# A change to a kernel

A Trainium2 kernel in raw Bass. Each change is traced through the code before it is run; then its result is given, and at the end why.

## The inputs

From the reference program:

~~~python
kernel_name = 'mk_adj_resnorm_d2_adj_r2_e32a69'
~~~

The reference program's inputs, by name, type and shape:

~~~text
x: float32 [4096, 256]
adj: bool [4096, 4096]
L0_gnn_masked_x: float32 [4096, 256]
L0_gnn_Wlq: float32 [256, 256]
L0_gnn_Wlk: float32 [256, 256]
L0_gnn_Wlv: float32 [256, 256]
L0_gnn_blv: float32 [256]
L0_gnn_Wgq: float32 [256, 256]
L0_gnn_Wgk: float32 [256, 256]
L0_gnn_Wgv: float32 [256, 256]
L0_gnn_bgv: float32 [256]
L0_gnn_Wes: float32 [256, 1]
L0_gnn_Wev: float32 [256, 256]
L0_gnn_bev: float32 [256]
L1_gnn_Wq: float32 [256, 256]
L1_gnn_Wk: float32 [256, 256]
L1_gnn_Wv: float32 [256, 256]
~~~

## The kernel

This version passes the check below. Parts that the changes do not touch are left out, as marked.

~~~python
from contextlib import ExitStack
import concourse.bass as bass
from concourse import mybir
F32 = mybir.dt.float32
F32R = mybir.dt.float32r
BF16 = mybir.dt.bfloat16
U8 = mybir.dt.uint8
U16 = mybir.dt.uint16
ALU = mybir.AluOpType
ACT = mybir.ActivationFunctionType
AX = mybir.AxisListType
P = 128
N = 4096
D = 256
H = D // P
TILES = N // P
PAIRS = TILES // 2
CHUNK = 1024
CHUNKS = N // CHUNK
BANK = 512
GROUP = 4
GROUPS = TILES // GROUP
RING = 3
SLAB = 4
SCALE = float(D) ** -0.5
EPS = 1e-5
MASKED = (-1e9, -1e30)
FLOOR = -1e29
TINY = 1e-30
# ... lines 30 to 35 stand in the diff
        self.layer, self.pair, self.par = layer, pair, par
        self.n = pair * 2 + (TILES * layer + par)
        self.m = pair + PAIRS * layer
    def after(self, k):
        q = self.par + k
        return Tile(self.layer, self.pair + q // 2, q % 2)
    def loads(self, dmas=1):
        return (self.m + 1) * (16 * dmas)
    def layer_loads(self, dmas=1):
        return (self.pair + 1) * (16 * dmas)
class Unit:
    def __init__(self, layer, i, b):
# ... lines 48 to 53 stand in the diff
    if layer == 0:
        body(0)
    with eng.Fori(1 - layer, count) as i:
        body(i)
def wait_used(eng, sem, value):
    if not isinstance(value, int) or value > 0:
        eng.wait_ge(sem, value)
def steps(eng, layer, step):
    first = Tile(layer, 0, 0)
    step(None, first, first.after(1))
    def body(pair):
        for par in range(2):
            cur = Tile(layer, pair, par)
            step(cur, cur.after(1), cur.after(2))
    loop(eng, layer, PAIRS - 1, body)
# ... lines 69 to 76 stand in the diff
            step(u.after(), u)
    loop(eng, layer, UNITS // BODY - 1, body)
    for b in range(BODY):
        u = Unit(layer, UNITS // BODY - 1, b)
        step(u.after() if b < BODY - 1 else None, u)
def adj_resnorm(nc, a, out):
    with ExitStack() as ctx:
        def sem(name):
            return ctx.enter_context(nc.semaphore(name))
        size = {F32: 4, F32R: 4, BF16: 2, U8: 1, U16: 2}
        top = [-(-nc.sbuf_base // 32) * 32]
        def place(name, shape, dt, at=None):
            nbytes = size[dt]
            for d in shape[1:]:
                nbytes *= d
            where = top if at is None else at
            t = nc.alloc_sbuf_tensor_at(name, shape, dt, offset=where[0])
            where[0] += -(-nbytes // 32) * 32
            return t
# ... lines 96 to 99 left out
        probs_at = list(top)
# ... lines 101 to 116 left out
        w_q = place("w_q", [P, 2, H, D], F32R)
# ... lines 118 to 135 left out
        w_v = place("w_v", [P, 2, H, D], F32R, probs_at)
        slab = place("slab", [P, 2, SLAB, D], F32, probs_at)
        x_hi = place("x_hi", [P, 2, H, UNIT * P], F32R, probs_at)
# ... lines 139 to 148 stand in the diff
        x_bar = place("x_bar", [P, H, P], F32, ring_at)
        gk = place("gk", [P, H, P], F32, ring_at)
        x_total = place("x_total", [P, H], F32, ring_at)
        ones_f = place("ones_f", [P, P], F32, ring_at)
        raw = {w: place(f"raw_{w}", [P, H, D], F32, values_at)
               for w in ("Wlq", "Wlk", "Wgq", "Wlv", "Wev", "Wq", "Wk", "Wv")}
        wlq_t = place("wlq_t", [P, H, D], F32, values_at)
        wlk_t = place("wlk_t", [P, H, D], F32, values_at)
        def psum(name, cols):
            return ctx.enter_context(nc.psum_tensor(name, [P, cols], F32))
        ps_scores = [psum(f"ps_scores{i}", CHUNK) for i in range(2)]
# ... lines 160 to 174 stand in the diff
        rows_res_in = [[sem(f"rows_res_in{l}{i}") for i in range(2)] for l in range(2)]
        adj_in = [sem(f"adj_in{i}") for i in range(2)]
        adj_t_in = [sem(f"adj_t_in{c}") for c in range(CHUNKS)]
        stored = [sem(f"stored{i}") for i in range(2)]
        const_set = sem("const_set")
        ident_set = sem("ident_set")
        ones_set = sem("ones_set")
# ... lines 182 to 185 left out
        setup_mm = sem("setup_mm")
        setup_hi = sem("setup_hi")
        setup_lo = sem("setup_lo")
        xt_mm = sem("xt_mm")
        xt_hi = sem("xt_hi")
        xt_lo = sem("xt_lo")
        keys_hi_set = sem("keys_hi_set")
        keys_lo_set = sem("keys_lo_set")
# ... lines 194 to 200 stand in the diff
        rt_mm = sem("rt_mm")
        rt_hi = sem("rt_hi")
        rt_lo = sem("rt_lo")
# ... lines 204 to 208 left out
        global_dot = sem("global_dot")
        edge_dot = sem("edge_dot")
        scores_mm = sem("scores_mm")
        mask_set = sem("mask_set")
# ... lines 213 to 218 left out
        pv_mm = sem("pv_mm")
        sums_used = sem("sums_used")
        out_read = sem("out_read")
# ... lines 222 to 225 left out
        def f32(t):
            return t.bitcast(F32)
        block = ctx.enter_context(nc.Block())
        @block.sync
# ... lines 230 to 242 stand in the diff
                    if g >= 2:
                        sp.wait_ge(xt_mm, UNITS * layer + SLAB // UNIT * (g - 1))
                    if layer == 1:
                        for par in range(2):
                            sp.wait_ge(stored[par], 16 * (SLAB // 2) * (g + 1))
                    sp.dma_start(slab[:, g % 2], view[g]).then_inc(slab_in[g % 2], 16)
            def load_rows_q(t):
                if t.layer == 0:
                    rows = masked_x[bass.ds(t.pair * (2 * P), 2 * P), :].rearrange("(t p) d -> p t d", p=P)
                else:
                    rows = x1_pairs[bass.ds(t.pair * P, P), :].rearrange("p (t d) -> p t d", d=D)
                sp.dma_start(rows_q[:], rows).then_inc(rows_q_in, 16)
            def load_rows_res(t):
                s = rows_res_in[t.layer][t.par]
                if t.layer == 0:
                    sp.dma_start(rows_max[:, t.par], masked_x[bass.ds(t.n * P, P), :]).then_inc(s, 16)
                    sp.dma_start(rows_res[:, t.par], x[bass.ds(t.n * P, P), :]).then_inc(s, 16)
# ... lines 260 to 262 left out
            def load_adj(t):
                sp.dma_start(adj8[:, t.par * N:(t.par + 1) * N], a["adj"][bass.ds(t.n * P, P), :]
                             ).then_inc(adj_in[t.par], 16)
            def load_adj_t(t, c):
                sp.dma_start_transpose(adj8.bitcast(U16)[:, c * CHUNK:(c + 1) * CHUNK],
                                       adj16[c * CHUNK:(c + 1) * CHUNK, bass.ds(t.pair * P, P)]
# ... lines 269 to 291 stand in the diff
                if far is not None and cur is not None and far.layer != cur.layer:
                    sp.wait_ge(w1_out, 32)
                    sp.wait_ge(q_mm, PAIRS)
                    sp.dma_start(f32(w_q[:]).rearrange(flat), w1_kept[1]).then_inc(w_q1_in, 16)
            flat = "p k h d -> p (k h d)"
# ... lines 297 to 312 stand in the diff
            first = Tile(1, 0, 0)
            sp.wait_ge(pt_mm, (TILES - 1) * GROUPS)
            sp.dma_start(f32(w_v[:]).rearrange(flat), w1_kept[0]).then_inc(w_v1_in, 16)
            load_slabs(1, x1, TILES // SLAB)
            load_rows_res(first)
            steps(sp, 1, step)
        @block.gpsimd
        def _(pool):
            nc.gpsimd.memset(ident[:], 0.0).then_inc(const_set, 1)
            pool.wait_ge(const_set, 1)
# ... lines 323 to 332 stand in the diff
                wait_used(pool, stored[t.par], t.loads() - 16)
                pool.wait_ge(var_step, t.n + 1)
                nc.gpsimd.tensor_tensor(rstd[:], var_eps[:], minus_half[:], ALU.pow)
                pool.drain()
                nc.gpsimd.tensor_scalar(out_rows[:, t.par], rows_res[:, t.par], mean_var[:, t.par, 0:1], rstd[:],
                                        ALU.subtract, ALU.mult).then_inc(normed, 1)
# ... lines 339 to 343 left out
                nc.gpsimd.dma_start(to, out_rows[:, t.par]).then_inc(stored[t.par], 16)
            def step(cur, nxt, far):
# ... lines 346 to 355 left out
            for par in range(2):
                pool.wait_ge(stored[par], 2 * 16 * PAIRS)
        @block.tensor
        def _(pe):
            def split_mm(dst, lhs, rhs, start=True, stop=True):
                terms = [(h, i, j) for h in range(H) for i, j in ((0, 0), (0, 1), (1, 0))]
                for n, (h, i, j) in enumerate(terms):
                    last = nc.tensor.matmul(dst, lhs(i, h), rhs(j, h), start=start and n == 0,
                                            stop=stop and n == len(terms) - 1)
                return last
            def transpose_w(dst, w):
                for h in range(H):
                    for k in range(H):
# ... lines 369 to 406 stand in the diff
                        last = nc.tensor.transpose(ps_t[t.slot][:, (h * UNIT + b) * P:(h * UNIT + b + 1) * P], rows,
# ... lines 408 to 424 stand in the diff
                    key_transposes(t)
                if v is not None:
                    value_product(v)
            def query_transposes(t):
                pe.wait_ge(rows_q_in, t.loads())
                for h in range(H):
                    for par in range(2):
                        last = nc.tensor.transpose(ps_proj[:, (2 * h + par) * P:(2 * h + par + 1) * P],
                                                   rows_q[:, par, h * P:(h + 1) * P], ident[:])
                last.then_inc(rt_mm, 1)
            def query_product(t):
                pe.wait_ge(rt_lo, t.m + 1)
                for half in range(H):
                    last = split_mm(ps_proj[:, half * 2 * P:(half + 1) * 2 * P],
                                    lambda k, h: w_q[:, k, h, half * P:(half + 1) * P],
                                    lambda k, h: r_split[:, k, h])
                last.then_inc(q_mm, 1)
            def edge_values(t):
                pe.wait_ge(q_lo, t.m + 1)
                for par in range(2):
                    last = split_mm(ps_proj[:, par * D:(par + 1) * D],
                                    lambda k, h: r_split[:, k, h, par * P:(par + 1) * P],
                                    lambda k, h: w_ev[:, k, h])
                last.then_inc(edge_mm, 1)
            def scores(t, c):
                dst = ps_scores[c % 2]
                for h in range(H):
                    for k, keys in ((0, keys_hi), (0, keys_lo), (1, keys_hi)):
                        for b in range(CHUNK // BANK):
                            col = c * CHUNK + b * BANK
                            last = nc.tensor.matmul(dst[:, b * BANK:(b + 1) * BANK], q_split[:, k, h, t.par * P:(t.par + 1) * P],
# ... lines 456 to 458 left out
                last.then_inc(scores_mm, 1)
            def prob_transposes(t, g):
                if g % 2 == 0:
                    pe.wait_ge(exped, t.n * CHUNKS + (g // 2 + 1))
                for b in range(GROUP):
                    col = (g * GROUP + b) * P
                    last = nc.tensor.transpose(ps_t[g % 2][:, b * P:(b + 1) * P], probs[:, t.par, col:col + P],
                                               ident[:])
                last.then_inc(pt_mm, 1)
            def values_product(t, g):
                for b in range(GROUP):
                    j, sl = g * GROUP + b, slice(b * P, (b + 1) * P)
                    nc.tensor.matmul(ps_out[:], pt_hi[:, g % RING, sl], values[:, j, :],
                                     start=j == 0, stop=False, skip_group_check=True)
# ... lines 473 to 487 stand in the diff
                        if c == 0:
                            pe.wait_ge(q_lo, nxt.m + 1)
                        if cur is not None or c >= 2 or nxt.layer:
# ... lines 491 to 502 stand in the diff
                        if g == 1 and far is not None and far.par == 0:
                            if far.layer != cur.layer:
                                pe.wait_ge(w_q1_in, 16)
# ... lines 506 to 534 stand in the diff
                steps(pe, layer, step)
        @block.scalar
# ... lines 537 to 567 stand in the diff
                        act.wait_ge(adj_in[t.par], t.layer_loads())
                    src = adj8[:, t.par * N + c * CHUNK:t.par * N + (c + 1) * CHUNK]
# ... lines 570 to 572 left out
                nc.scalar.activation(mask[:, c], src, ACT.Copy, scale=-MASKED[t.layer], bias=MASKED[t.layer]
                                     ).then_inc(mask_set, 1)
            def next_mask(t, c):
                act.wait_ge(masked, t.n * CHUNKS + (c + 1 - CHUNKS))
                mask_chunk(t, c)
            def exp_chunk(t, c):
                if c == 0:
                    act.wait_ge(max_set, t.n + 1)
                    wait_used(act, sums_used, t.n - 1)
                    if t.layer == 0:
                        nc.scalar.activation(ge_exp[:, t.par], row_max[:, t.par, 4:6], ACT.Exp,
                                             bias=neg_max[:, t.par:t.par + 1], accum_out=sums[:, t.par, 4:5])
                chunk = probs[:, t.par, c * CHUNK:(c + 1) * CHUNK]
                nc.scalar.activation(chunk, chunk, ACT.Exp, bias=neg_max[:, t.par:t.par + 1],
                                     accum_out=sums[:, t.par, c:c + 1]).then_inc(exped, 1)
            def query_rows_hi(t):
                act.wait_ge(rt_mm, t.m + 1)
                hi(r_split[:, 0], ps_proj[:]).then_inc(rt_hi, 1)
            def query_hi(t):
                act.wait_ge(q_mm, t.m + 1)
                hi(q_split[:, 0], ps_proj[:]).then_inc(q_hi, 1)
# ... lines 594 to 607 stand in the diff
                    next_mask(far, 0)
# ... lines 609 to 615 stand in the diff
                    next_mask(far, 2)
                if cur is not None:
                    prob_hi(cur, 2)
                if masks:
                    next_mask(far, 3)
                if cur is not None:
                    prob_hi(cur, 3)
# ... lines 623 to 628 left out
                if nxt is not None:
                    exp_chunk(nxt, 1)
                if cur is not None:
                    for g in range(5, GROUPS):
                        prob_hi(cur, g)
                if cur is not None and nxt is None and cur.layer == 0:
                    for c in range(CHUNKS):
# ... lines 636 to 644 stand in the diff
                steps(act, layer, step)
        @block.vector
        def _(dve):
            def lo(dst, src, hi_half):
                return nc.vector.tensor_tensor(dst, src, f32(hi_half), ALU.subtract)
            dve.wait_ge(setup_mm, 1)
# ... lines 651 to 692 stand in the diff
            def row_dots(t):
                dve.wait_ge(rows_q_in, t.loads())
                wait_used(dve, exped, t.n * CHUNKS + (1 - 2 * CHUNKS))
                for k, vec, dot in ((0, u_bc, global_dot), (1, wes_bc, edge_dot)):
                    nc.vector.tensor_tensor_reduce(out=dot_out[:], in0=rows_q[:, t.par], in1=vec[:], scale=1.0,
                                                   scalar=0.0, op0=ALU.mult, op1=ALU.add,
                                                   accum_out=row_max[:, t.par, 4 + k:5 + k]).then_inc(dot, 1)
                    dve.wait_ge(dot, t.n + 1)
            def query_rows_lo(t):
                dve.wait_ge(rt_hi, t.m + 1)
                lo(r_split[:, 1], ps_proj[:], r_split[:, 0]).then_inc(rt_lo, 1)
            def query_lo(t):
                dve.wait_ge(q_hi, t.m + 1)
                lo(q_split[:, 1], ps_proj[:], q_split[:, 0]).then_inc(q_lo, 1)
# ... lines 707 to 710 left out
            def mask_scores(t, c):
                count = dve.compute_val(t.n * CHUNKS + (c + 1))
                dve.wait_ge(keys_lo_set, UNITS * (t.layer + 1))
                dve.wait_ge(mask_set, count)
                dve.wait_ge(scores_mm, count)
                nc.vector.tensor_tensor_reduce(out=probs[:, t.par, c * CHUNK:(c + 1) * CHUNK], in0=ps_scores[c % 2][:],
                                               in1=mask[:, c], scale=1.0, scalar=-3e38, op0=ALU.add, op1=ALU.max,
                                               accum_out=row_max[:, t.par, c:c + 1]).then_inc(masked, 1)
            def set_max(t):
                dve.wait_ge(masked, t.n * CHUNKS + CHUNKS)
                wait_used(dve, exped, t.n * CHUNKS - CHUNKS)
                nc.vector.tensor_reduce(neg_max[:, t.par:t.par + 1], row_max[:, t.par, 0:6 if t.layer == 0 else 5],
                                        AX.X, ALU.max, negate=True).then_inc(max_set, 1)
            def prob_lo(t, g):
                dve.wait_ge(pt_hi_set, t.n * GROUPS + (g + 1))
                lo(pt_lo[:, g % RING], ps_t[g % 2][:], pt_hi[:, g % RING]).then_inc(pt_lo_set, 1)
            def epilogue(t):
                if t.layer == 0:
                    before = t.n * EPI_STEPS[0]
                else:
                    before = t.n * EPI_STEPS[1] + TILES * (EPI_STEPS[0] - EPI_STEPS[1])
                done = [0]
                def then(ins):
                    done[0] += 1
                    ins.then_inc(epi_step, 1)
                    dve.wait_ge(epi_step, before + done[0])
                p = t.par
                d, r = den[:, p:p + 1], rden[:, 0:1]
                dve.wait_ge(exped, t.n * CHUNKS + CHUNKS)
                if t.layer == 0:
                    then(nc.vector.reduce_sum(d, sums[:, p, 0:5], AX.X))
                    then(nc.vector.reciprocal(r, d))
                    nc.vector.tensor_scalar(ge_w[:], ge_exp[:, p], r, None, ALU.mult).then_inc(sums_used, 1)
# ... lines 744 to 748 left out
                    add = y_tmp[:]
                    dve.wait_ge(rows_res_in[0][p], t.layer_loads(2))
                else:
                    nc.vector.reduce_sum(d, sums[:, p, 0:4], AX.X).then_inc(sums_used, 1)
# ... lines 753 to 755 left out
                    add = rows_max[:, p]
                    dve.wait_ge(rows_res_in[1][p], t.layer_loads())
                    dve.wait_ge(normed, t.n - 1)
                dve.wait_ge(pv_mm, t.n * GROUPS + GROUPS)
# ... lines 760 to 762 left out
                nc.vector.scalar_tensor_tensor(out=out_t, in0=ps_out[:, D:2 * D], scalar=r, in1=y_tmp[:],
                                               op0=ALU.mult, op1=ALU.add).then_inc(out_read, 1)
                dve.wait_ge(out_read, t.n + 1)
                if t.layer == 0:
                    then(nc.vector.tensor_tensor(y_tmp[:], y_tmp[:], rows_max[:, p], ALU.max))
                    then(nc.vector.tensor_tensor(rows_res[:, p], y_tmp[:], rows_res[:, p], ALU.add))
                nc.vector.bn_stats(stats[:], rows_res[:, p])
                dve.drain()
                nc.vector.bn_aggr(mean_var[:, p], stats[:]).then_inc(stats_set, 1)
                assert done[0] == EPI_STEPS[t.layer]
# ... lines 773 to 779 stand in the diff
                if queries:
                    query_rows_lo(far)
# ... lines 782 to 784 left out
                if nxt is not None:
# ... lines 786 to 792 left out
                if cur is not None:
                    for g in range(2, GROUPS):
                        prob_lo(cur, g)
                        if g == 3 and queries:
                            query_lo(far)
                        if g == 5 and edges:
                            edge_rows(nxt)
                    epilogue(cur)
                    if edges:
# ... lines 802 to 813 stand in the diff
                        nc.vector.memset(row_max[:, par, 4:5], FLOOR).then_inc(floor_set, 1)
                    dve.wait_ge(floor_set, 2)
                steps(dve, layer, step)
_INS = ['x', 'adj', 'L0_gnn_masked_x', 'L0_gnn_Wlq', 'L0_gnn_Wlk', 'L0_gnn_Wlv', 'L0_gnn_blv', 'L0_gnn_Wgq',
        'L0_gnn_Wgk', 'L0_gnn_Wgv', 'L0_gnn_bgv', 'L0_gnn_Wes', 'L0_gnn_Wev', 'L0_gnn_bev', 'L1_gnn_Wq',
        'L1_gnn_Wk', 'L1_gnn_Wv']
# ... lines 820 to 835 left out
~~~

## The check

Each version is built for the chip and then run in the instruction-level simulator with its race detector on. The run must end, and the outputs must be finite and agree with the reference within bounds. A version can fail by a data race, a semaphore race, a deadlock, NaN or inf, wrong values, a read of memory that it has not written, or a refusal by the build. The simulator fills memory that was never written with NaN and refuses most reads of bytes that still belong to an earlier tile. The race detector takes semaphore waits and drains, with what follows from them, as order. Queue order serves between TensorE's matmuls and transposes, except in the row-tile case below; on another engine it does not order a compute instruction's write after an earlier compute instruction's read, whatever the distance. It also counts as data races, when nothing orders them, two engines on one PSUM bank and 32-partition quadrant, reads included; two matmuls from different row tiles of one tiling mode into one bank and quadrant; and two Pool instructions in which different Q7 cores both read or both write the same 16 partitions, the cores being counted from each operand's start partition. A wait on an engine's compute instruction covers its earlier compute instructions. Most reads of SBUF or PSUM bytes last written under another tensor's name are refused, padding included.

## Change 1, to the kernel above

~~~diff
--- before.py
+++ after.py
@@ -30,6 +30,7 @@
 EPI_STEPS = (7, 3)
 UNIT = 2
 UNITS = TILES // UNIT
+BIAS_ROWS = 33
 BODY = 2 * SLAB // UNIT
 class Tile:
     def __init__(self, layer, pair, par):
@@ -48,6 +49,8 @@
         self.layer, self.i, self.b, self.slot = layer, i, b, b % 2
         self.u = i * BODY + b
         self.n = i * BODY + (UNITS * layer + b)
+    def before(self):
+        return Unit(self.layer, self.i, self.b - 1)
     def after(self):
         return Unit(self.layer, self.i + (self.b + 1) // BODY, (self.b + 1) % BODY)
 def loop(eng, layer, count, body):
@@ -69,8 +72,10 @@
     cur = Tile(layer, PAIRS - 1, 0)
     step(cur, cur.after(1), Tile(1, 0, 0) if layer == 0 else None)
     step(cur.after(1), None, None)
-def units(eng, layer, step):
+def units(eng, layer, step, after_first=None):
     step(Unit(layer, 0, 0), None)
+    if after_first is not None:
+        after_first()
     def body(i):
         for b in range(BODY):
             u = Unit(layer, i, b)
@@ -139,10 +144,10 @@
         x_lo = place("x_lo", [P, 2, H, UNIT * P], F32R, probs_at)
         w_v1 = place("w_v1", [P, 2, H, D], F32R, probs_at)
         w_q1 = place("w_q1", [P, 2, H, D], F32R, probs_at)
-        blv = place("blv", [1, D], F32, probs_at)
-        blv_hi = place("blv_hi", [1, D], F32R, probs_at)
-        blv_lo = place("blv_lo", [1, D], F32R, probs_at)
-        ones = place("ones", [1, P], F32R, probs_at)
+        blv = place("blv", [BIAS_ROWS, D], F32, probs_at)
+        blv_split = place("blv_split", [BIAS_ROWS, D], F32R, probs_at)
+        blv_rows = place("blv_rows", [BIAS_ROWS, P], F32R, probs_at)
+        x_sums = place("x_sums", [P, UNITS, H], F32, probs_at)
         wgk = place("wgk", [P, H, D], F32, ring_at)
         wgv = place("wgv", [P, H, D], F32, ring_at)
         wgq_t = place("wgq_t", [P, H, D], F32, ring_at)
@@ -160,15 +165,14 @@
         ps_t = [psum(f"ps_t{i}", BANK) for i in range(2)]
         ps_out = psum("ps_out", BANK)
         ps_proj = psum("ps_proj", BANK)
-        ps_value = [ps_scores[s][:, 0:BANK] for s in range(2)]
-        ps_sum = [ps_out[:, 0:1], ps_scores[0][:, BANK:BANK + 1]]
+        ps_value = [ps_scores[b // 2][:, b % 2 * BANK:(b % 2 + 1) * BANK] for b in range(BODY)]
         x1 = nc.dram_tensor("x1_rows", (N, D), F32).ap()
         w1_kept = nc.dram_tensor("w1_kept", (2, P, 2 * H * D), F32).ap()
         x1_pairs = x1.rearrange("(n two) d -> n (two d)", two=2)
         out_pairs = out.rearrange("(n two) d -> n (two d)", two=2)
         adj16 = a["adj"].bitcast(U16)
         masked_x, x = a["L0_gnn_masked_x"], a["x"]
-        weights_in = [sem(f"weights_in{i}") for i in range(2)]
+        weights_in = [sem(f"weights_in{i}") for i in range(3)]
         biases_in = sem("biases_in")
         slab_in = [sem(f"slab_in{i}") for i in range(2)]
         rows_q_in = sem("rows_q_in")
@@ -194,7 +198,7 @@
         value_mm = sem("value_mm")
         value_hi = sem("value_hi")
         value_lo = sem("value_lo")
-        sums_read = sem("sums_read")
+        x_summed = sem("x_summed")
         mean_step = sem("mean_step")
         global_mm = sem("global_mm")
         global_set = sem("global_set")
@@ -230,13 +234,11 @@
         def _(sp):
             def w_rows(w):
                 return w.rearrange("(h p) d -> p h d", p=P)
-            for w in ("Wlq", "Wlk"):
-                sp.dma_start(raw[w][:], w_rows(a["L0_gnn_" + w])).then_inc(weights_in[0], 16)
-            for w in ("Wgq", "Wlv", "Wev"):
-                sp.dma_start(raw[w][:], w_rows(a["L0_gnn_" + w])).then_inc(weights_in[1], 16)
-            for w in ("Wv", "Wq", "Wk"):
-                sp.dma_start(raw[w][:], w_rows(a["L1_gnn_" + w])).then_inc(weights_in[1], 16)
-            sp.dma_start(blv[:], a["L0_gnn_blv"].rearrange("(o d) -> o d", o=1)).then_inc(weights_in[1], 16)
+            for k, w in ((0, "L0_gnn_Wlq"), (0, "L0_gnn_Wlk"), (1, "L1_gnn_Wq"), (1, "L1_gnn_Wk"),
+                         (2, "L0_gnn_Wgq"), (2, "L1_gnn_Wv"), (2, "L0_gnn_Wlv"), (2, "L0_gnn_Wev")):
+                sp.dma_start(raw[w[7:]][:], w_rows(a[w])).then_inc(weights_in[k], 16)
+            row = a["L0_gnn_blv"].rearrange("(o d) -> o d", o=1)
+            sp.dma_start(blv[:], row.to_broadcast([BIAS_ROWS, D])).then_inc(weights_in[2], 16)
             def load_slabs(layer, rows, end, start=0):
                 view = rows.rearrange("(g s p) d -> g p s d", s=SLAB, p=P)
                 for g in range(start, end):
@@ -269,23 +271,27 @@
                                        ).then_inc(adj_t_in[c], 16)
             def step(cur, nxt, far):
                 if far is not None:
+                    if far.par == 0:
+                        pairs, tiles = sp.compute_val(far.m), sp.compute_val(far.n)
+                        sp.wait_ge(rt_mm, pairs)
+                        if cur.layer == 0:
+                            sp.wait_ge(global_dot, tiles)
+                            sp.wait_ge(edge_dot, tiles)
+                        if far.layer != cur.layer:
+                            for par in range(2):
+                                sp.wait_ge(stored[par], 16)
+                        load_rows_q(far)
                     if far.layer == 0:
                         if cur is not None:
                             sp.wait_ge(mask_set, far.n * CHUNKS - CHUNKS)
                         load_adj(far)
                     elif far.par == 0:
-                        sp.wait_ge(mask_set, far.n * CHUNKS)
+                        used = sp.compute_val(far.n * CHUNKS)
+                        if cur.layer == 1:
+                            sp.wait_ge(xt_mm, 2 * UNITS)
+                        sp.wait_ge(mask_set, used)
                         for c in range(CHUNKS):
                             load_adj_t(far, c)
-                    if far.par == 0:
-                        sp.wait_ge(rt_mm, far.m)
-                        if cur.layer == 0:
-                            sp.wait_ge(global_dot, far.n)
-                            sp.wait_ge(edge_dot, far.n)
-                        if far.layer != cur.layer:
-                            for par in range(2):
-                                sp.wait_ge(stored[par], 16)
-                        load_rows_q(far)
                 if nxt is not None and cur is not None:
                     wait_used(sp, normed, nxt.n - 1)
                     load_rows_res(nxt)
@@ -297,16 +303,16 @@
             first = Tile(0, 0, 0)
             load_rows_q(first)
             load_slabs(0, x, 2)
-            sp.wait_ge(setup_lo, 7)
+            sp.wait_ge(setup_lo, 8)
             sp.dma_start(w1_kept[0], f32(w_v1[:]).rearrange(flat)).then_inc(w1_out, 16)
             sp.dma_start(w1_kept[1], f32(w_q1[:]).rearrange(flat)).then_inc(w1_out, 16)
-            load_slabs(0, x, TILES // SLAB, 2)
             sp.dma_start(wgk[:], w_rows(a["L0_gnn_Wgk"])).then_inc(biases_in, 16)
             sp.dma_start(wgv[:], w_rows(a["L0_gnn_Wgv"])).then_inc(biases_in, 16)
             for t, name in ((gv_bc, "bgv"), (bev_bc, "bev")):
                 row = a["L0_gnn_" + name].rearrange("(o d) -> o d", o=1)
                 sp.dma_start(t[:], row.to_broadcast([P, D])).then_inc(biases_in, 16)
             sp.dma_start(wes_bc[:], a["L0_gnn_Wes"].rearrange("d o -> o d").to_broadcast([P, D])).then_inc(biases_in, 16)
+            load_slabs(0, x, TILES // SLAB, 2)
             load_rows_res(first)
             load_adj(first)
             steps(sp, 0, step)
@@ -323,10 +329,14 @@
             nc.gpsimd.affine_select(out=ident[:], in_=ident[:], compare_op=ALU.not_equal, fill=1.0, base=0,
                                     pattern=[[-1, P]], channel_multiplier=1).then_inc(ident_set, 1)
             nc.gpsimd.memset(ones_f[:], 1.0).then_inc(ones_set, 1)
-            nc.gpsimd.memset(f32(ones[:]), 1.0).then_inc(ones_set, 1)
+            nc.gpsimd.memset(f32(blv_rows[:]), 0.0).then_inc(const_set, 1)
+            pool.wait_ge(const_set, 2)
+            for row in (0, BIAS_ROWS - 1):
+                nc.gpsimd.memset(f32(blv_rows[row:row + 1]), 1.0).then_inc(ones_set, 1)
+            pool.wait_ge(ones_set, 3)
             nc.gpsimd.memset(minus_half[:], -0.5).then_inc(const_set, 1)
             nc.gpsimd.memset(eps[:], EPS).then_inc(const_set, 1)
-            pool.wait_ge(const_set, 3)
+            pool.wait_ge(const_set, 4)
             def norm(t):
                 pool.wait_ge(stats_set, t.n + 1)
                 nc.gpsimd.tensor_tensor(var_eps[:], mean_var[:, t.par, 1:2], eps[:], ALU.add).then_inc(var_step, 1)
@@ -369,38 +379,29 @@
                         last = nc.tensor.transpose(dst[:, h * D + k * P:h * D + k * P + P],
                                                    w[:, k, h * P:(h + 1) * P], ident[:])
                 return last
+            def weight_product(dst, w, v):
+                for h in range(H):
+                    for k in range(H):
+                        last = nc.tensor.matmul(dst[:, h * D:(h + 1) * D], w[:, k, h * P:(h + 1) * P], v[:, k, :],
+                                                start=k == 0, stop=k == H - 1)
+                return last
             pe.wait_ge(ident_set, 1)
             pe.wait_ge(weights_in[0], 16 * 2)
             transpose_w(ps_t[0], raw["Wlq"]).then_inc(setup_mm, 1)
             transpose_w(ps_t[1], raw["Wlk"]).then_inc(setup_mm, 1)
-            pe.wait_ge(weights_in[1], 16 * 7)
+            pe.wait_ge(weights_in[1], 16 * 2)
+            weight_product(ps_value[0], raw["Wq"], raw["Wk"]).then_inc(setup_mm, 1)
+            pe.wait_ge(setup_lo, 2)
+            weight_product(ps_value[2], wlq_t, wlk_t).then_inc(setup_mm, 1)
+            pe.wait_ge(weights_in[2], 16 * 5)
             transpose_w(ps_out, raw["Wgq"]).then_inc(setup_mm, 1)
-            transpose_w(ps_proj, raw["Wv"]).then_inc(setup_mm, 1)
-            for h in range(H):
-                for k in range(H):
-                    last = nc.tensor.matmul(ps_scores[0][:, h * D:(h + 1) * D], raw["Wq"][:, k, h * P:(h + 1) * P],
-                                            raw["Wk"][:, k, :], start=k == 0, stop=k == H - 1)
-            last.then_inc(setup_mm, 1)
-            pe.wait_ge(setup_lo, 2)
-            for h in range(H):
-                for k in range(H):
-                    last = nc.tensor.matmul(ps_scores[1][:, h * D:(h + 1) * D], wlq_t[:, k, h * P:(h + 1) * P],
-                                            wlk_t[:, k, :], start=k == 0, stop=k == H - 1)
-            last.then_inc(setup_mm, 1)
-            pe.wait_ge(setup_lo, 8)
-            pe.wait_ge(ones_set, 2)
+            transpose_w(ps_value[1], raw["Wv"]).then_inc(setup_mm, 1)
             def key_transposes(t):
                 s, first_tile = t.b * UNIT // SLAB, t.b * UNIT % SLAB
                 if first_tile == 0:
                     pe.wait_ge(slab_in[s], (t.i + (TILES // SLAB // 2 * t.layer + 1)) * 16)
-                if t.layer == 0:
-                    begins = isinstance(t.u, int) and t.u == 0
-                    ends = isinstance(t.u, int) and t.u == UNITS - 1
-                    for b in range(UNIT):
-                        for h in range(H):
-                            nc.tensor.matmul(ps_sum[h], slab[:, s, first_tile + b, h * P:(h + 1) * P], ones_f[:, 0:1],
-                                             start=begins and b == 0, stop=ends and b == UNIT - 1,
-                                             skip_group_check=True)
+                if t.layer == 0 and (not isinstance(t.u, int) or t.u >= 2):
+                    pe.wait_ge(x_summed, t.n - 1)
                 for h in range(H):
                     for b in range(UNIT):
                         rows = slab[:, s, first_tile + b, h * P:(h + 1) * P]
@@ -408,17 +409,15 @@
                                                    ident[:])
                 last.then_inc(xt_mm, 1)
             def value_product(v):
-                s = v.slot
                 pe.wait_ge(xt_lo, v.n + 1)
-                if v.layer or not isinstance(v.u, int) or v.u >= 2:
-                    pe.wait_ge(value_lo, v.n - 1)
+                if v.layer or not isinstance(v.u, int) or v.u >= BODY:
+                    pe.wait_ge(value_lo, v.n + (1 - BODY))
                 for b in range(UNIT):
-                    dst = ps_value[s][:, b * D:(b + 1) * D]
-                    last = split_mm(dst, lambda k, h: (x_hi, x_lo)[k][:, s, h, b * P:(b + 1) * P],
+                    dst = ps_value[v.b][:, b * D:(b + 1) * D]
+                    last = split_mm(dst, lambda k, h: (x_hi, x_lo)[k][:, v.slot, h, b * P:(b + 1) * P],
                                     lambda k, h: w_v[:, k, h], stop=v.layer == 1)
                     if v.layer == 0:
-                        nc.tensor.matmul(dst, ones[:], blv_hi[:], start=False, stop=False)
-                        last = nc.tensor.matmul(dst, ones[:], blv_lo[:], start=False, stop=True)
+                        last = nc.tensor.matmul(dst, blv_rows[:], blv_split[:], start=False, stop=True)
                 last.then_inc(value_mm, 1)
             def key_value_unit(t, v):
                 if t is not None:
@@ -473,15 +472,35 @@
                     last = nc.tensor.matmul(ps_out[:, 0:D], pt_lo[:, g % RING, sl], values[:, j, 0:D],
                                             start=False, stop=j == TILES - 1, skip_group_check=True)
                 last.then_inc(pv_mm, 1)
+            def global_products():
+                pe.wait_ge(mean_step, 1 + H)
+                pe.wait_ge(biases_in, 16 * 5)
+                for h in range(H):
+                    for k in range(H):
+                        last = nc.tensor.matmul(ps_proj[:, h * P:(h + 1) * P], wgk[:, k, h * P:(h + 1) * P],
+                                                x_bar[:, k], start=k == 0, stop=k == H - 1)
+                last.then_inc(global_mm, 1)
+                for k in range(H):
+                    last = nc.tensor.matmul(ps_out[:, 0:D], x_bar[:, k], wgv[:, k], start=k == 0, stop=k == H - 1)
+                last.then_inc(global_mm, 1)
+            def global_vector():
+                pe.wait_ge(global_set, 1)
+                for k in range(H):
+                    last = nc.tensor.matmul(ps_t[0][:, 0:D], gk[:, k], wgq_t[:, k], start=k == 0, stop=k == H - 1)
+                last.then_inc(global_mm, 1)
             def step(cur, nxt, far):
                 for c in range(CHUNKS):
+                    if cur is None and nxt.layer == 0 and c == 1:
+                        global_products()
+                    if cur is None and nxt.layer == 0 and c == 2:
+                        global_vector()
                     if c == 3:
                         if far is not None and far.par == 0:
                             pe.wait_ge(q_lo, far.m)
                             if cur.layer == 0:
                                 pe.wait_ge(edge_set, far.n)
                             query_transposes(far)
-                        if cur is not None:
+                        if cur is not None and nxt is not None:
                             prob_transposes(cur, 0)
                             prob_transposes(cur, 1)
                     if nxt is not None:
@@ -491,12 +510,15 @@
                             pe.wait_ge(masked, nxt.n * CHUNKS + (c - 1))
                         scores(nxt, c)
                 if cur is None and nxt.layer == 0:
+                    pe.wait_ge(global_set, 3)
                     edge_values(nxt)
                 if cur is not None:
                     for g in range(GROUPS):
                         pe.wait_ge(pt_lo_set, cur.n * GROUPS + (g + 1))
                         if g + 2 < GROUPS:
                             prob_transposes(cur, g + 2)
+                        elif far is None and nxt is not None or far is not None and far.layer != cur.layer:
+                            prob_transposes(nxt, g + 2 - GROUPS)
                         if g == 0:
                             wait_used(pe, out_read, cur.n)
                         values_product(cur, g)
@@ -506,29 +528,16 @@
                             query_product(far)
                         if g == 3 and nxt is not None and nxt.par == 0 and nxt.layer == 0:
                             edge_values(nxt)
-            first = Tile(0, 0, 0)
-            query_transposes(first)
-            query_product(first)
+            def first_queries():
+                pe.wait_ge(setup_lo, 4)
+                query_product(Tile(0, 0, 0))
+                pe.wait_ge(setup_lo, 8)
+                pe.wait_ge(ones_set, 3)
+            query_transposes(Tile(0, 0, 0))
             for layer in range(2):
                 if layer:
                     pe.wait_ge(w_v1_in, 16)
-                units(pe, layer, key_value_unit)
-                if layer == 0:
-                    pe.wait_ge(mean_step, H)
-                    pe.wait_ge(biases_in, 16 * 5)
-                    for h in range(H):
-                        for k in range(H):
-                            last = nc.tensor.matmul(ps_proj[:, h * P:(h + 1) * P], wgk[:, k, h * P:(h + 1) * P],
-                                                    x_bar[:, k], start=k == 0, stop=k == H - 1)
-                    last.then_inc(global_mm, 1)
-                    for k in range(H):
-                        last = nc.tensor.matmul(ps_out[:, 0:D], x_bar[:, k], wgv[:, k], start=k == 0, stop=k == H - 1)
-                    last.then_inc(global_mm, 1)
-                    pe.wait_ge(global_set, 1)
-                    for k in range(H):
-                        last = nc.tensor.matmul(ps_t[0][:, 0:D], gk[:, k], wgq_t[:, k], start=k == 0, stop=k == H - 1)
-                    last.then_inc(global_mm, 1)
-                    pe.wait_ge(global_set, 3)
+                units(pe, layer, key_value_unit, first_queries if layer == 0 else None)
                 pe.wait_ge(keys_hi_set, UNITS * (layer + 1))
                 pe.wait_ge(keys_lo_set, UNITS * (layer + 1))
                 pe.wait_ge(value_lo, UNITS * (layer + 1))
@@ -537,31 +546,36 @@
         def _(act):
             def hi(dst, src, **kw):
                 return nc.scalar.activation(dst, src, ACT.Copy, **kw)
-            act.wait_ge(weights_in[1], 16 * 7)
+            act.wait_ge(setup_mm, 3)
+            hi(w_q1[:, 0], ps_value[0]).then_inc(setup_hi, 1)
+            act.wait_ge(setup_mm, 4)
+            hi(w_q[:, 0], ps_value[2], scale=SCALE).then_inc(setup_hi, 1)
+            act.wait_ge(weights_in[2], 16 * 5)
             hi(w_v[:, 0], raw["Wlv"][:]).then_inc(setup_hi, 1)
             hi(w_ev[:, 0], raw["Wev"][:]).then_inc(setup_hi, 1)
-            hi(blv_hi[:], blv[:]).then_inc(setup_hi, 1)
-            act.wait_ge(setup_mm, 3)
+            hi(blv_split[:], blv[:]).then_inc(setup_hi, 1)
+            act.wait_ge(setup_mm, 5)
             hi(wgq_t[:], ps_out[:]).then_inc(setup_hi, 1)
-            act.wait_ge(setup_mm, 4)
-            hi(w_v1[:, 0], ps_proj[:]).then_inc(setup_hi, 1)
-            act.wait_ge(setup_mm, 5)
-            hi(w_q1[:, 0], ps_scores[0][:, 0:BANK]).then_inc(setup_hi, 1)
             act.wait_ge(setup_mm, 6)
-            hi(w_q[:, 0], ps_scores[1][:, 0:BANK], scale=SCALE).then_inc(setup_hi, 1)
+            hi(w_v1[:, 0], ps_value[1]).then_inc(setup_hi, 1)
             def unit_values(v, k):
                 return values[:, bass.ds(v.u * UNIT, UNIT), k * D:(k + 1) * D]
+            def values_hi(v):
+                act.wait_ge(value_mm, v.n + 1)
+                hi(unit_values(v, 0), ps_value[v.b]).then_inc(value_hi, 1)
             def key_value_unit(t, v):
                 if t is not None:
                     act.wait_ge(xt_mm, t.n + 1)
                     if t.layer or not isinstance(t.u, int) or t.u >= 2:
                         act.wait_ge(value_mm, t.n - 1)
                     hi(x_hi[:, t.slot], ps_t[t.slot][:]).then_inc(xt_hi, 1)
+                if v is not None and v.b > 0:
+                    values_hi(v.before())
+                if t is not None:
                     act.wait_ge(xt_hi, t.n + 1)
                     hi(keys_hi[:, :, bass.ds(t.u * (UNIT * P), UNIT * P)], f32(x_hi[:, t.slot])).then_inc(keys_hi_set, 1)
-                if v is not None:
-                    act.wait_ge(value_mm, v.n + 1)
-                    hi(unit_values(v, 0), ps_value[v.slot]).then_inc(value_hi, 1)
+                if v is not None and v.b == BODY - 1:
+                    values_hi(v)
             def mask_chunk(t, c):
                 if t.layer == 0:
                     if c == 0:
@@ -594,14 +608,20 @@
             def prob_hi(t, g):
                 act.wait_ge(pt_mm, t.n * GROUPS + (g + 1))
                 if g < RING:
-                    wait_used(act, out_read, t.n)
+                    last_group = max(k for k in range(GROUPS) if k % RING == g)
+                    wait_used(act, pv_mm, t.n * GROUPS + (last_group + 1 - GROUPS))
                 else:
                     act.wait_ge(pv_mm, t.n * GROUPS + (g + 1 - RING))
                 hi(pt_hi[:, g % RING], ps_t[g % 2][:]).then_inc(pt_hi_set, 1)
             def step(cur, nxt, far):
                 queries = far is not None and far.par == 0
                 masks = far is not None and (cur is None or far.layer == cur.layer)
-                if cur is not None:
+                if cur is not None and nxt is None:
+                    prob_hi(cur, 0)
+                    exp_chunk(cur, 2)
+                    prob_hi(cur, 1)
+                    exp_chunk(cur, 3)
+                elif cur is not None:
                     exp_chunk(cur, 2)
                     exp_chunk(cur, 3)
                 if masks:
@@ -609,7 +629,7 @@
                     next_mask(far, 1)
                 if queries:
                     query_rows_hi(far)
-                if cur is not None:
+                if cur is not None and nxt is not None:
                     prob_hi(cur, 0)
                     prob_hi(cur, 1)
                 if masks:
@@ -636,9 +656,8 @@
                         next_mask(Tile(1, 0, 0), c)
             first = Tile(0, 0, 0)
             query_rows_hi(first)
-            query_hi(first)
             for layer in range(2):
-                units(act, layer, key_value_unit)
+                units(act, layer, key_value_unit, (lambda: query_hi(first)) if layer == 0 else None)
                 if layer == 0:
                     for c in range(CHUNKS):
                         mask_chunk(first, c)
@@ -651,42 +670,53 @@
             nc.vector.tensor_copy(wlq_t[:], ps_t[0][:]).then_inc(setup_lo, 1)
             dve.wait_ge(setup_mm, 2)
             nc.vector.tensor_copy(wlk_t[:], ps_t[1][:]).then_inc(setup_lo, 1)
-            dve.wait_ge(setup_hi, 3)
+            dve.wait_ge(setup_hi, 1)
+            lo(w_q1[:, 1], ps_value[0], w_q1[:, 0]).then_inc(setup_lo, 1)
+            dve.wait_ge(setup_hi, 2)
+            nc.vector.scalar_tensor_tensor(out=w_q[:, 1], in0=ps_value[2], scalar=SCALE,
+                                           in1=f32(w_q[:, 0]), op0=ALU.mult, op1=ALU.subtract).then_inc(setup_lo, 1)
+            dve.wait_ge(setup_hi, 5)
             lo(w_v[:, 1], raw["Wlv"][:], w_v[:, 0]).then_inc(setup_lo, 1)
             lo(w_ev[:, 1], raw["Wev"][:], w_ev[:, 0]).then_inc(setup_lo, 1)
-            lo(blv_lo[:], blv[:], blv_hi[:]).then_inc(setup_lo, 1)
-            dve.wait_ge(setup_hi, 5)
-            lo(w_v1[:, 1], ps_proj[:], w_v1[:, 0]).then_inc(setup_lo, 1)
-            dve.wait_ge(setup_hi, 6)
-            lo(w_q1[:, 1], ps_scores[0][:, 0:BANK], w_q1[:, 0]).then_inc(setup_lo, 1)
+            row = slice(BIAS_ROWS - 1, BIAS_ROWS)
+            lo(blv_split[row], blv[row], blv_split[row]).then_inc(setup_lo, 1)
             dve.wait_ge(setup_hi, 7)
-            nc.vector.scalar_tensor_tensor(out=w_q[:, 1], in0=ps_scores[1][:, 0:BANK], scalar=SCALE,
-                                           in1=f32(w_q[:, 0]), op0=ALU.mult, op1=ALU.subtract).then_inc(setup_lo, 1)
+            lo(w_v1[:, 1], ps_value[1], w_v1[:, 0]).then_inc(setup_lo, 1)
             def unit_values(v, k):
                 return values[:, bass.ds(v.u * UNIT, UNIT), k * D:(k + 1) * D]
+            def values_lo(v):
+                dve.wait_ge(value_hi, v.n + 1)
+                lo(unit_values(v, 1), ps_value[v.b], unit_values(v, 0)).then_inc(value_lo, 1)
             def key_value_unit(t, v):
                 if t is not None:
                     dve.wait_ge(xt_hi, t.n + 1)
                     if t.layer or not isinstance(t.u, int) or t.u >= 2:
                         dve.wait_ge(keys_lo_set, t.n - 1)
                     lo(x_lo[:, t.slot], ps_t[t.slot][:], x_hi[:, t.slot]).then_inc(xt_lo, 1)
-                if v is not None:
-                    dve.wait_ge(value_hi, v.n + 1)
-                    lo(unit_values(v, 1), ps_value[v.slot], unit_values(v, 0)).then_inc(value_lo, 1)
-            def global_terms():
-                dve.wait_ge(xt_mm, UNITS)
-                for h in range(H):
-                    nc.vector.tensor_copy(x_total[:, h:h + 1], ps_sum[h]).then_inc(sums_read, 1)
-                dve.wait_ge(sums_read, H)
+                    if t.layer == 0:
+                        nc.vector.tensor_reduce(x_sums[:, bass.ds(t.u, 1), :].rearrange("p o h -> p (o h)"),
+                                                ps_t[t.slot][:].rearrange("p (h j) -> p h j", h=H),
+                                                AX.X, ALU.add).then_inc(x_summed, 1)
+                if v is not None and v.b > 0:
+                    values_lo(v.before())
+                if v is not None and v.b == BODY - 1:
+                    values_lo(v)
+            def mean_row():
+                dve.wait_ge(x_summed, UNITS)
+                nc.vector.tensor_reduce(x_total[:], x_sums[:].rearrange("p j h -> p h j"), AX.X, ALU.add
+                                        ).then_inc(mean_step, 1)
+                dve.wait_ge(mean_step, 1)
                 dve.wait_ge(ones_set, 1)
                 for h in range(H):
                     nc.vector.tensor_scalar(x_bar[:, h], ones_f[:], x_total[:, h:h + 1], 1.0 / N, ALU.mult, ALU.mult
                                             ).then_inc(mean_step, 1)
+            def global_key_value():
                 dve.wait_ge(global_mm, 1)
                 nc.vector.tensor_copy(gk[:], ps_proj[:, 0:D]).then_inc(global_set, 1)
                 dve.wait_ge(biases_in, 16 * 5)
                 dve.wait_ge(global_mm, 2)
                 nc.vector.tensor_tensor(gv_bc[:], ps_out[:, 0:D], gv_bc[:], ALU.add).then_inc(global_set, 1)
+            def global_vector():
                 dve.wait_ge(global_mm, 3)
                 nc.vector.tensor_scalar(u_bc[:], ps_t[0][:, 0:D], SCALE, None, ALU.mult).then_inc(global_set, 1)
                 dve.wait_ge(global_set, 3)
@@ -773,7 +803,14 @@
             def step(cur, nxt, far):
                 queries = far is not None and far.par == 0
                 edges = nxt is not None and nxt.par == 0 and nxt.layer == 0
-                if nxt is not None:
+                if cur is None and edges:
+                    mask_scores(nxt, 0)
+                    global_key_value()
+                    mask_scores(nxt, 1)
+                    global_vector()
+                    row_dots(nxt)
+                    mask_scores(nxt, 2)
+                elif nxt is not None:
                     mask_scores(nxt, 0)
                     mask_scores(nxt, 1)
                     mask_scores(nxt, 2)
@@ -802,12 +839,10 @@
                         edge_rows(nxt.after(1))
             first = Tile(0, 0, 0)
             query_rows_lo(first)
-            query_lo(first)
             for layer in range(2):
-                units(dve, layer, key_value_unit)
+                units(dve, layer, key_value_unit, (lambda: query_lo(first)) if layer == 0 else None)
                 if layer == 0:
-                    global_terms()
-                    row_dots(first)
+                    mean_row()
                     dve.wait_ge(w1_out, 32)
                 else:
                     for par in range(2):
~~~

### Trace

1. The hunks in order.
- Constants, `Unit.before`, and an `after_first` hook in `units`.
- SBUF: `blv`/`blv_split`/`blv_rows` of 33 rows, and `x_sums`.
- PSUM: four `ps_value` banks instead of two; `ps_sum` goes.
- Semaphores: three `weights_in`; `x_summed` for `sums_read`.
- SP: weight order, the `rows_q` load before the adj loads, biases before slabs 2 to 7, `setup_lo` 8.
- Pool: `blv_rows` memsets, `const_set` 4, `ones_set` 3.
- PE: setup order, a K=33 bias matmul, global products inside `step`, early transposes for each layer's last tile.
- ACT and DVE: setup order, value halves one unit late, mean by `tensor_reduce`, `prob_hi` waiting on `pv_mm`, global terms inside `step`.

2. Setup counts. `setup_mm`: Wlq 1, Wlk 2, WqWk 3, wlq/wlk product 4, Wgq 5, Wv 6. ACT waits 3, 4, then 5 for `ps_out` and 6 for `ps_value[1]`: these match. `setup_hi`: w_q1 1, w_q 2, w_v 3, w_ev 4, blv 5, wgq_t 6, w_v1 7. DVE waits 1, 2, 5, 7: these match. `setup_lo`: wlq_t 1, wlk_t 2, w_q1 3, w_q 4, w_v 5, w_ev 6, blv 7, w_v1 8. PE needs 2 before the product, 4 for w_q, 8 for the rest; SP stores w_v1 and w_q1 after 8. `weights_in[2]` receives five DMAs, 80, as both waiters expect; `w[7:]` gives the raw names.

3. Bias rows. Is every byte of the K=33 operands written? `memset(f32(blv_rows[:]), 0.0)` covers rows 0 to 32, then rows 0 and 32 become 1.0. `blv` is broadcast to 33 rows, ACT rounds all 33 into `blv_split`, and DVE replaces row 32 with `blv - hi` in place after `setup_hi` 5. The sum is hi + 0·hi (31 rows) + lo, the former value. Partition 32 starts a quadrant for all operands of the DVE instruction.

4. Pool cores. The row-32 memset runs on core 0 counted from its start, while core 2 wrote partition 32 earlier. `pool.wait_ge(const_set, 2)` is met only by the `blv_rows` memset and covers `ones_f`. `ones_set` 3 precedes the next full-width memset. `const_set` ends at 4.

5. Slots of `ps_value`. BODY is 4; each b has its own bank, `ps_scores[b//2]` half b%2. `value_product` of unit 4 waits `value_lo >= 1`, unit 0; unit 15 waits 12, unit 11: the right previous users. ACT and DVE do unit 0 at b=1, unit 1 at b=2, units 2 and 3 at b=3; the last body repeats this with `t` None, so all 16 units are counted. Can this block? At b=3 values of v need `value_mm` v, whose PE product needs `xt_lo` v, issued a unit earlier, and, once its bank has been used, `value_lo` of the bank's previous user, issued in the body before; the next transpose needs slabs already asked for. No cycle.

6. ACT rewrites `x_hi[slot]` at unit u: the PE reader is covered by `value_mm >= t.n - 1`. ACT's own keys_hi read of u-2 is covered by its wait on `xt_hi` of u-1, a later ACT instruction. PE rewriting `ps_t[slot]` at layer 0 waits `x_summed >= t.n - 1`: unit u-2's reduce, hence also its `lo`. In layer 1, `value_product` of u-2 waited `xt_lo`.

7. Mean. `x_sums` gets [P, 2] at each u, reducing 256 columns per h; `ps_t` is h-major, so the split is right. `mean_row` waits 16, reduces j away, waits `mean_step` 1, then makes two `x_bar` rows: 3 = 1 + H for PE. Does `mask_scores` later overwrite `x_sums`, which overlays probs, unordered with DVE's own read? The wait on `mean_step` 1 closes that.

8. Global products in step(None, first). After scores(0), which waited `q_lo`, `ps_proj` is free; `ps_out` was last read by wgq_t, covered by `setup_lo` 8; `ps_t[0]` is covered by `mean_step`. PE runs scores0, global 1 and 2, scores1, `global_set` 1, global 3, then scores2 on `masked` 1. DVE runs mask0, gk, gv, mask1, u_bc, dots, mask2. Each wait finds its producer already issued. PE waits `global_set` 3 before `edge_values` reuses `ps_proj`, which also frees `ps_t[0]` and `ps_out` for the next step. The ring overlays are first written after `pt_mm` 1, later than these PE reads.

9. SP order. Does `rows_q` before `load_adj` close a cycle? At cur=0, far=2, SP needs `rt_mm` 1 and both dots 2. The call placing tile 1's dots is left out. The load of far's rows already needed those dots, and DVE issues `query_rows_lo(far)`, which needs those rows, before the left-out lines of the same step that follow. So tile 1's dots must come from an earlier step or the masks of `nxt`, whose adj was loaded a trip before. At far=Tile(1,0,0) dots 32 and `stored` 16 are long due. `xt_mm` 32 in layer 1 comes from units whose slabs SP has already loaded. Biases before slab 2 wait only for `setup_lo` 8, which no late slab feeds.

10. `prob_hi` slots. RING 3: slot 0's last user is group 6, slot 1's is 7, slot 2's is 5. The waits are n·8-1, n·8, n·8-2 on `pv_mm`, exactly those products; at n=0 none is positive and `wait_used` skips them. DVE's pt_lo follows by `pt_hi_set`. `ps_out` keeps its own `out_read` wait in PE.

11. Last tile. With cur=30, nxt=31, far is Tile(1,0,0) or None, so the `elif` holds at g=6 and 7 only here; the next step skips its c=3 transposes since nxt is None. `ps_t[0]` is free by `pt_lo_set` 30·8+7. `exped` 31·4+1 comes from `exp_chunk(nxt, 0)`; its own line is left out, but chunk 1 stands before prob_hi(30, 5). ACT then takes prob_hi 0, exp 2, prob_hi 1, exp 3; PE's group 4 waits for chunk 2. `pt_mm` 248 still means tile 30, so SP's `w_v` overwrite of probs par 0 stays safe.

12. The `first_queries` chain: `rt_mm` comes from a transpose before the units; ACT and DVE run the row halves first, one key unit, then `query_hi`/`query_lo`; PE runs unit 0's transposes, then the product. The orders agree.

13. No fault follows from the printed lines. The riskiest new access is PE refilling `ps_t[slot]` while DVE still reduces it, closed by `pe.wait_ge(x_summed, t.n - 1)`; next are the ring slots under the relaxed `pv_mm` wait, whose counts are exact. The left-out DVE lines leave some doubt. The forecast is a pass.

Verdict before the run: it passes the check (chance of passing: 85 in 100).

### Result

The version passed the check.

## Why change 1 passed

A near version failed with a data race:

~~~text
RaceCondition: Serialization hazard (Pool instruction with Q7 core 0 writing SBUF partitions 32-47 then Pool instruction with Q7 core 2 writing SBUF partitions 32-47): the earlier instruction is Pool instruction #11 and engine Pool is only synchronized with Pool instructions through #9 when the current instruction issues; two Q7 cores both reading, or both writing, the same 16 SBUF partitions at the same time can corrupt data and hang the Pool engine (seen on trn2 hardware). Make the Pool engine wait for the earlier instruction's completion before it issues the current one.
Earlier instruction:
[cut]
~~~

From that version to this one:

~~~diff
--- before.py
+++ after.py
@@ -334,4 +334,5 @@
             for row in (0, BIAS_ROWS - 1):
                 nc.gpsimd.memset(f32(blv_rows[row:row + 1]), 1.0).then_inc(ones_set, 1)
+            pool.wait_ge(ones_set, 3)
             nc.gpsimd.memset(minus_half[:], -0.5).then_inc(const_set, 1)
             nc.gpsimd.memset(eps[:], EPS).then_inc(const_set, 1)
~~~

The easiest place to break was on Pool, where the bias operand grew to 33 rows. The change writes `blv_rows[row:row + 1]` for row 32 with a one-partition memset, so that operand starts at partition 32 and its Q7 core 0 writes partitions 32-47. The memsets after it, `minus_half` and `eps`, are issued next on the same engine. If an operand starts at partition 0 and reaches past partition 32, core 2 writes that same block.

`pool.wait_ge(ones_set, 3)` keeps this right. `ones_set` gets one increment from `ones_f` and one from each of the two row memsets, so 3 means that the row-32 memset has completed.

The near version differs only by lacking this line. Its message names core 0, then core 2, both writing partitions 32-47, with Pool synchronized only through #9 while the earlier instruction is #11. The pair is likely the row-32 memset and the `minus_half` memset; the instruction texts are cut and the shape of `minus_half` is not printed.

The deciding rule comes from the message: Pool must wait for the earlier instruction's completion before it issues one in which another core writes the same 16 partitions. The GPSIMD skill page adds that consecutive Pool instructions are no barrier between cores.

On a chip. No chip run of this version is shown, and a pass in the simulator leaves that open.

The trace in hindsight. The forecast was right. Step 4 decided it: it counted core 0 for the row-32 memset and tied `ones_set` 3 to the next full-width memset. Its clause that `const_set` 2 is met only by the `blv_rows` memset recounts correctly: `ident` gives 1, `blv_rows` 2, `minus_half` and `eps` 3 and 4. The counts of `setup_lo` (8), `setup_hi` (7), `weights_in[2]` (80), the `ps_value` reuse and the `pv_mm` slots also recount correctly. One clause of step 5 is false: in the last body `t` is None only for its last unit (`u.after() if b < BODY - 1 else None`), though all 16 units are still counted. Step 9 inferred the place of tile 1's dots from left-out lines, and step 11 that of `exp_chunk(nxt, 0)`; the pass settles both doubts for the simulator only. Step 4's "full-width" for `minus_half` rests on an unprinted shape, which the message makes likely.

To carry over. When a Pool memset of a slice starting at a partition other than 0 is added, count its Q7 cores from that start and check that a Pool wait that covers it, or an explicit drain, stands before the next Pool instruction in which another core writes the same 16 partitions.
